# A change to a kernel

A Trainium2 kernel in raw Bass. Each change is traced through the code before it is run; then its result is given, and at the end why.

## The kernel

This version passes the check below. Parts that the changes do not touch are left out, as marked.

~~~python
from collections import namedtuple
from contextlib import ExitStack
import numpy as np
import concourse.bass as bass
from concourse import mybir
F32 = mybir.dt.float32
ALU = mybir.AluOpType
ACT = mybir.ActivationFunctionType
AX = mybir.AxisListType
P = 128
C = 64
HEADS, HD = 4, 16
WIN = 4
N = WIN * WIN
HID = 256
ROWS = 16
QW = 32
GPS = 4
SLOTS = 8
LAG = 7
PEEL = 16
RELS = (2 * WIN - 1) ** 2
KERNEL = 25
MODES = 128
T = 256
LNUP = 2.0 ** 16
EXP_SET = "natural_log_exp_and_others"
GELU_SET = "gelu_and_others"
Group = namedtuple("Group", "base off")
# ... lines 30 to 62 left out
def swin_then_fourier(nc, x, qkv_wt, qkv_b, v_b, proj_wt, proj_b, logit_scale, cpb_w1t, cpb_b1, cpb_w2t,
                      n1g, n1b, n2g, n2b, fc1_wt, fc1_b, fc2_wt, fc2_b, w_real, w_imag,
                      coords, pick, parity, mean, dft, inverse, average, out, y, mix):
    B, H, W, _ = x.shape
    NS = B * H // ROWS
    G = NS * GPS
    BL1, NCH = out.shape[0], C
    HALF = W // 2
    xr = x.rearrange("b h w c -> (b h) w c")
    yr = y.rearrange("b h c w -> (b h) c w")
    with ExitStack() as ctx:
        def sb(name, cols):
            return ctx.enter_context(nc.sbuf_tensor(name, [P, cols], F32))
        def sem(name):
            return ctx.enter_context(nc.semaphore(name))
        ps = ctx.enter_context(nc.psum_tensor("ps", [P, 8, 512], F32))
        arena = sb("arena", 2 * T * C)
        used = [0]
        def carve(cols):
            a = used[0]
            used[0] += cols
            assert used[0] <= 2 * T * C
            return arena[:, a:a + cols]
# ... lines 86 to 91 left out
        wpe = carve(2 * C).rearrange("p (e n) -> p e n", e=2)
# ... lines 93 to 95 left out
        par = carve(4)
        g1, o1, g2, o2, be1, be2 = (carve(1) for _ in range(6))
# ... lines 98 to 107 left out
        xin = carve(4 * P).rearrange("p (s n) -> p s n", s=4)
        xT = carve(4 * P).rearrange("p (s n) -> p s n", s=4)
        xTo = [carve(512) for _ in range(4)]
# ... lines 111 to 121 left out
        vexp = carve(1024).rearrange("p (s h e d) -> p s h e d", s=SLOTS, h=HEADS, e=2)
        oT = carve(512).rearrange("p (a s i) -> p a s i", a=2, i=N)
        sq1, l1, r1, dn1, x1T = (carve(512) for _ in range(5))
        sq2, l2, r2, dn2, yg = (carve(512) for _ in range(5))
        x1o = [carve(512) for _ in range(4)]
        hT = [carve(1024).rearrange("p (a n) -> p a n", a=2) for _ in range(2)]
        ystripe = [sb(f"ystripe{i}", ROWS * HALF)[:, :].rearrange("p (r q n) -> p r q n", r=ROWS, q=GPS)
                   for i in range(2)]
        NB = 4
# ... lines 131 to 138 left out
        M = ps[:, 0:2, :]
        S = ps[:, 2, :]
        PV = ps[:, 3:5, 0:256]
        V1, V2 = ps[:, 2, :], ps[:, 7, :]
        D1, H2, TR = ps[:, 5, :], ps[:, 6, :], ps[:, 7, :]
        consts, made, set_up = sem("consts"), sem("made"), sem("set_up")
        made_id, wts = sem("made_id"), sem("wts")
        x_in, y_out = sem("x_in"), sem("y_out")
        xT_ps, qkvA_ps, qkvB_ps, S_ps, pvA_ps, pvB_ps, proj_ps = (
            sem(n + "_ps") for n in ("xT", "qkvA", "qkvB", "S", "pvA", "pvB", "proj"))
        var1_ps, var2_ps, fc1a_ps, fc1b_ps, fc2a_ps, fc2b_ps = (
            sem(n + "_ps") for n in ("var1", "var2", "fc1a", "fc1b", "fc2a", "fc2b"))
        xT_sb, squared, logged, rooted, exped, oT_sb = (
            sem(n) for n in ("xT_sb", "squared", "logged", "rooted", "exped", "oT_sb"))
        sq1_sb, l1_sb, r1_sb, sq2_sb, l2_sb, r2_sb = (
            sem(n + "_sb") for n in ("sq1", "l1", "r1", "sq2", "l2", "r2"))
        gelu0, gelu1 = sem("gelu0"), sem("gelu1")
        qkvA_sb, qkvB_sb, summed, clamped, kT_sb, qT_sb = (
            sem(n) for n in ("qkvA_sb", "qkvB_sb", "summed", "clamped", "kT_sb", "qT_sb"))
        biased, maxed, prob_sum, prob_rec, pT_sb = (
            sem(n) for n in ("biased", "maxed", "prob_sum", "prob_rec", "pT_sb"))
        dn1_sb, x1_sb, dn2_sb = sem("dn1_sb"), sem("x1_sb"), sem("dn2_sb")
        xo_sb, v0_sb, v1_sb, scaled, kn_sb, qe_sb = (
            sem(n) for n in ("xo_sb", "v0_sb", "v1_sb", "scaled", "kn_sb", "qe_sb"))
        shifted, probs, x1o_sb, yg_sb, y_sb = (
            sem(n) for n in ("shifted", "probs", "x1o_sb", "yg_sb", "y_sb"))
        w_in = [sem("w_in0"), sem("w_in1")]
        v_ps, v_sb, m_ps, m_sb = sem("v_ps"), sem("v_sb"), sem("m_ps"), sem("m_sb")
        m_out = [sem(f"m_out{i}") for i in range(NB)]
        ch_in = [sem(f"ch_in{i}") for i in range(NB)]
        o_ps, o_act, o_dve, rows_out = sem("o_ps"), sem("o_act"), sem("o_dve"), sem("rows_out")
        def there(g):
            return not isinstance(g.base, int) or 0 <= g.base + g.off < G
        def need(eng, s, g, per=1):
            if there(g):
                assert isinstance(g.base, int) or PEEL + g.off >= 0
                eng.wait_ge(s, g.base * per + (g.off + 1) * per)
        def after(eng, *users):
            for s, g in users:
                if there(g):
                    need(eng, s, g)
                    return
        def before(g, n=1):
            return Group(g.base, g.off - n)
        def ring(g, n):
            return (g.off + (g.base if isinstance(g.base, int) else 0)) % n
        def over_groups(eng, step, unroll):
            for i in range(PEEL):
                step(i, 0)
            with eng.Fori(PEEL, G, unroll) as s:
                for k in range(unroll):
                    step(s, k)
            for i in range(G, G + LAG):
                step(i, 0)
        def ago(s, k):
            return [Group(s, k - d) for d in range(LAG + 2)]
        def by_token(t):
            return t.rearrange("p (s n e) -> p s n e", s=4, e=2)
        def windowed(t):
            return t.rearrange("p (s e n) -> p s n e", s=4, e=2)
        consts_in = 16 * 41
        block = ctx.enter_context(nc.Block())
        @block.sync
        def _(sp):
            n = [0]
            def const(dst, src):
                n[0] += 1
                sp.dma_start(dst, src).then_inc(consts, 16)
            sp.wait_ge(set_up, 5)
            for a in range(2):
                const(wqkv[a * C:a * C + C, :], qkv_wt)
# ... lines 210 to 235 left out
            def mix_loads(c2, j, first):
                if not first:
                    sp.wait_ge(v_ps, c2 * 2 + (j - 1))
                sp.dma_start(wri[j][:, 0:P], w_real[bass.ds(c2 * 2 + j, 1)].rearrange("a m k -> (a m) k")).then_inc(w_in[j], 16)
                sp.dma_start(wri[j][:, P:2 * P], w_imag[bass.ds(c2 * 2 + j, 1)].rearrange("a m k -> (a m) k")).then_inc(w_in[j], 16)
            def mix_store(c2, j):
                sp.wait_ge(m_sb, c2 * 2 + j + 1)
                sp.dma_start(mix[bass.ds(c2 * 2 + j, 1)].rearrange("a p n -> (a p) n"), amat[j][:, :]).then_inc(m_out[j], 16)
            mix_loads(0, 0, True)
            mix_loads(0, 1, True)
# ... lines 246 to 252 left out
            def load_x(s, q, g):
                need(sp, xT_ps, before(g))
                for a in range(2):
                    src = xr[bass.ds(s * ROWS, ROWS)][:, a * HALF + q * QW:a * HALF + q * QW + QW, :]
                    src = src.rearrange("r (p e j) c -> p e r j c", e=2, j=WIN)
                    for p in range(4):
                        for e in range(2):
                            sp.dma_start(xin[e:P:2, p, a * C:a * C + C], src[p, e]).then_inc(x_in, 16)
            def store_y(s, h):
                need(sp, y_sb, h)
                for a in range(2):
                    sp.dma_start(
                        yr[bass.ds(s * ROWS, ROWS), :, a * HALF:(a + 1) * HALF].rearrange("r c n -> c r n"),
                        ystripe[ring(h, 8) // GPS][a * C:(a + 1) * C].rearrange("p r q n -> p r (q n)")).then_inc(y_out, 16)
            for i in range(G + 8 if G < 24 else 16):
                if i < G:
                    load_x(i // GPS, i % GPS, Group(i, 0))
                if i % GPS == 1 and i >= 9:
                    store_y((i - 9) // GPS, Group(i - 9, GPS - 1))
            with sp.Fori(2, NS // 2) as d:
                for k in range(8):
                    load_x(d * 2 + k // GPS, k % GPS, Group(d * 8, k))
                    if k % GPS == 1:
                        store_y(d * 2 + (k // GPS - 2), Group(d * 8, k - 9 + GPS - 1))
            for i in range(G, G + 8):
                if i % GPS == 1:
                    store_y((i - 9) // GPS, Group(i - 9, GPS - 1))
            sp.wait_ge(y_out, 32 * NS)
            for j in range(2):
                sp.wait_ge(m_out[j], 16 * (NCH // 2))
            def channel_in(b, cq, j, before):
                if before is not None:
                    sp.wait_ge(o_ps, before)
                c = cq * NB + j
                sp.dma_start(amat[j][:, :], mix[bass.ds(c, 1)].rearrange("a p n -> (a p) n")).then_inc(ch_in[j], 16)
                sp.dma_start(xch[j][:, :].rearrange("p (k n) -> p k n", k=2),
                             y[b].rearrange("(k t) c n -> t k c n", k=2)[:, :, bass.ds(c, 1), :].rearrange("t k c n -> t k (c n)")).then_inc(ch_in[j], 16)
# ... lines 290 to 296 left out
        def _(pe):
# ... lines 298 to 321 left out
            def mix_step2(c2, j, first):
                pe.wait_ge(v_sb, c2 * 2 + j + 1)
                if not first:
                    pe.wait_ge(m_sb, c2 * 2 + (j - 1))
                for k in range(2):
                    for r in range(2):
                        ins = mm(ps[:, j, k * T:(k + 1) * T], vri[j][:, r * T + k * P:r * T + (k + 1) * P],
                                 invm[:, r * T:(r + 1) * T], start=(r == 0), stop=(r == 1))
                ins.then_inc(m_ps, 1)
            for j in range(2):
                mix_step(0, j, True)
# ... lines 333 to 343 left out
            def step(s, k):
                i0, i1, i2, i3, i4, i5, i6, i7, i8 = ago(s, k)
                def turn_x(g):
                    if there(g):
                        need(pe, x_in, g, 16 * 16)
                        after(pe, (l2_sb, i7), (xT_sb, before(g)))
                        for p in range(4):
                            ins = pe.transpose(TR[:, p * P:(p + 1) * P], xin[:, p, :], ident)
                        ins.then_inc(xT_ps, 1)
                def project_qkv(g, pp, done):
                    if there(g):
                        if pp == 0:
                            need(pe, xT_sb, g)
                            after(pe, (gelu0, i5), (gelu1, i6), (qkvB_sb, before(g)))
                        else:
                            need(pe, qkvA_sb, g)
                        for pl in range(2):
                            for a in range(2):
                                ins = mm(M[:, a, pl * 256:pl * 256 + 3 * C], xT[a * C:a * C + C, 2 * pp + pl, :],
                                         wqkv[a * C:a * C + C, :], start=True, stop=True, tile_position=(a * C, 0))
                        ins.then_inc(done, 1)
                def scores(g):
                    if there(g):
                        need(pe, qT_sb, g)
                        need(pe, kT_sb, g)
                        after(pe, (l1_sb, i5), (biased, before(g)))
                        for sl in range(SLOTS):
                            for q in range(2):
                                for e in range(2):
                                    c0 = sl * 64 + q * 32
                                    for cg in range(4):
                                        r = slice(32 * cg, 32 * cg + 32)
                                        ins = mm(S[r, c0 + e:c0 + 32:2], qT[r, sl, q, e:64:2],
                                                 kT[r, sl, q, e:32:2], start=True, stop=True,
                                                 tile_position=(32 * cg, 32 * cg))
                        ins.then_inc(S_ps, 1)
                def weighted(g, d, done):
                    if there(g):
                        if d == 0:
                            need(pe, pT_sb, g)
                            need(pe, v0_sb, g)
                            need(pe, v1_sb, g)
                            need(pe, oT_sb, before(g))
                        else:
                            need(pe, pvA_ps, g)
                        for sl in range(SLOTS):
                            c0 = (sl // 2 % 2 * 4 + sl // 4 * 2 + sl % 2) * 32 + d * N
                            for h in range(HEADS):
                                for b in range(2):
                                    cg = 2 * b + d
                                    r = slice(32 * cg, 32 * cg + 32)
                                    ins = mm(PV[32 * h:32 * h + 32, b, c0:c0 + N], vexp[r, sl, h, :, :],
                                             pT[r, sl, h // 2, h % 2, :], start=True, stop=True,
                                             tile_position=(32 * cg, 32 * h))
                        ins.then_inc(done, 1)
                def project(g):
                    if there(g):
                        need(pe, oT_sb, g)
                        need(pe, dn1_sb, before(g))
                        d1 = D1.rearrange("p (s i e) -> p s i e", e=2, i=N)
                        for e in range(2):
                            for a in range(2):
                                ins = mm(d1[a * C:a * C + C, :, :, e], wpe[:, e, :], oT[:, a, :, :],
                                         start=True, stop=True, tile_position=(0, a * C))
                        ins.then_inc(proj_ps, 1)
                def variance1(g):
                    if there(g):
                        need(pe, sq1_sb, g)
                        after(pe, (biased, i2), (l1_sb, before(g)))
                        mm(V1, ones, sq1, start=True, stop=True).then_inc(var1_ps, 1)
                def variance2(g):
                    if there(g):
                        need(pe, sq2_sb, g)
                        after(pe, (xT_sb, i0), (l2_sb, before(g)))
                        mm(V2, ones, sq2, start=True, stop=True).then_inc(var2_ps, 1)
                def first_layer(g, kk, done):
                    if there(g):
                        if kk == 0:
                            need(pe, x1_sb, g)
                            after(pe, (gelu1, i6), (qkvB_sb, i1), (gelu0, before(g)))
                        else:
                            after(pe, (qkvB_sb, i1), (gelu0, g))
                        for a in range(2):
                            ins = mm(M[:, a, :], w1[a * C:a * C + C, kk * P:(kk + 1) * P], x1T[a * C:a * C + C, :],
                                     start=True, stop=True, tile_position=(a * C, 0))
                        ins.then_inc(done, 1)
                def second_layer(g, kk, done):
                    if there(g):
                        if kk == 0:
                            need(pe, gelu0, g)
                            need(pe, dn2_sb, before(g))
                        else:
                            need(pe, gelu1, g)
                        for a in range(2):
                            ins = mm(H2[a * C:a * C + C, :], w2[:, kk, :], hT[kk][:, a, :],
                                     start=(kk == 0), stop=(kk == 1), tile_position=(0, a * C))
                        ins.then_inc(done, 1)
                weighted(i4, 0, pvA_ps)
                turn_x(i0)
                first_layer(i6, 1, fc1b_ps)
                weighted(i4, 1, pvB_ps)
                second_layer(i6, 0, fc2a_ps)
                second_layer(i6, 1, fc2b_ps)
                first_layer(i5, 0, fc1a_ps)
                scores(i2)
                project(i4)
                project_qkv(i0, 0, qkvA_ps)
                variance2(i6)
                variance1(i4)
                project_qkv(i0, 1, qkvB_ps)
            over_groups(pe, step, 1)
            def channel(b, cq, j, first):
                pe.wait_ge(ch_in[j], cq * 32 + (b * (NCH // NB) + 1) * 32)
                if not first:
                    pe.wait_ge(o_dve if j % 2 else o_act, cq * 2 + (b * (NCH // 2) + j // 2 - 1))
                for k in range(2):
                    for r in range(2):
                        ins = mm(ps[:, j, k * T:(k + 1) * T], amat[j][:, r * T + k * P:r * T + (k + 1) * P],
                                 xch[j][:, r * T:(r + 1) * T], start=(r == 0), stop=(r == 1))
                ins.then_inc(o_ps, 1)
            for b in range(BL1):
                for j in range(NB):
# ... lines 466 to 470 left out
        def _(act):
# ... lines 472 to 477 left out
            def mix_step(c2, j, first):
                act.wait_ge(v_ps, c2 * 2 + j + 1)
                if not first:
                    act.wait_ge(m_ps, c2 * 2 + (j - 1))
                f(vri[j][:, :], mmb[j], ACT.Copy).then_inc(v_sb, 1)
            for j in range(2):
                mix_step(0, j, True)
# ... lines 485 to 487 left out
            def step(s, k):
                i0, i1, i2, i3, i4, i5, i6, i7, i8 = ago(s, k)
                def keep_x(g):
                    if there(g):
                        need(act, xT_ps, g)
                        need(act, qkvB_ps, before(g))
                        need(act, xo_sb, before(g))
                        f(xT.rearrange("p s n -> p (s n)"), TR, ACT.Copy).then_inc(xT_sb, 1)
                def square(g):
                    if there(g):
                        need(act, qkvB_sb, g)
                        need(act, summed, before(g))
                        f(sq, qkv[ring(g, 4)][:, 0:2].rearrange("p w s n -> p (w s n)"), ACT.Square).then_inc(squared, 1)
                def log_norm(g):
                    if there(g):
                        need(act, clamped, g)
                        f(lss, ssc[ring(g, 2)], ACT.Ln, scale=LNUP).then_inc(logged, 1)
                def root_norm(g):
                    if there(g):
                        need(act, logged, g)
                        need(act, qe_sb, before(g, 2))
                        need(act, kn_sb, before(g, 2))
                        f(rn[ring(g, 2)].rearrange("p w s h -> p (w s h)"), lss, ACT.Exp, scale=-0.5, bias=up)\
                            .then_inc(rooted, 1)
                def exponent(g):
                    if there(g):
                        need(act, shifted, g)
                        f(prob[ring(g, 2)], prob[ring(g, 2)], ACT.Exp).then_inc(exped, 1)
                def keep_o(g):
                    if there(g):
                        need(act, pvB_ps, g)
                        need(act, proj_ps, before(g))
                        f(oT.rearrange("p a (s b j) i -> p b (a s) (j i)", b=2, j=2),
                          PV.rearrange("p b (s n) -> p b s n", n=32), ACT.Copy).then_inc(oT_sb, 1)
                def square1(g):
                    if there(g):
                        need(act, proj_ps, g)
                        need(act, var1_ps, before(g))
                        f(sq1, D1, ACT.Square, bias=be1).then_inc(sq1_sb, 1)
                def log1(g):
                    if there(g):
                        need(act, var1_ps, g)
                        f(l1, V1, ACT.Ln, bias=eps).then_inc(l1_sb, 1)
                def root1(g):
                    if there(g):
                        need(act, l1_sb, g)
                        need(act, dn1_sb, before(g))
                        f(r1, l1, ACT.Exp, scale=-0.5).then_inc(r1_sb, 1)
                def square2(g):
                    if there(g):
                        need(act, fc2b_ps, g)
                        need(act, var2_ps, before(g))
                        f(sq2, H2, ACT.Square, bias=be2).then_inc(sq2_sb, 1)
                def log2(g):
                    if there(g):
                        need(act, var2_ps, g)
                        f(l2, V2, ACT.Ln, bias=eps).then_inc(l2_sb, 1)
                def root2(g):
                    if there(g):
                        need(act, l2_sb, g)
                        need(act, dn2_sb, before(g))
                        f(r2, l2, ACT.Exp, scale=-0.5).then_inc(r2_sb, 1)
                def gelu(g, kk, ready, free, done):
                    if there(g):
                        need(act, ready, g)
                        need(act, free, before(g))
                        f(hT[kk], M, ACT.Gelu, bias=b1[:, kk:kk + 1]).then_inc(done, 1)
                act.preload_act_table_set(EXP_SET)
                log_norm(i2)
                square1(i5)
                root_norm(i2)
                log2(i7)
                root2(i7)
                log1(i5)
                exponent(i3)
                root1(i5)
                act.preload_act_table_set(GELU_SET)
                gelu(i6, 1, fc1b_ps, fc2b_ps, gelu1)
                keep_o(i4)
                square(i1)
                square2(i6)
                gelu(i5, 0, fc1a_ps, fc2a_ps, gelu0)
                keep_x(i0)
            over_groups(act, step, 4)
            def put(b, cq, j):
                act.wait_ge(o_ps, cq * NB + (b * NCH + j + 1))
                f(orow[:, :, :, bass.ds(cq * NB + j, 1)].rearrange("p k n c -> p (k n) c"),
                  ps[:, j, :].unsqueeze(2), ACT.Copy).then_inc(o_act, 1)
            act.wait_ge(y_out, 32 * NS)
            for b in range(BL1):
                if b:
                    act.wait_ge(rows_out, 64 * b)
# ... lines 580 to 591 left out
        def _(dve):
# ... lines 593 to 598 left out
            dve.wait_ge(consts, consts_in)
            dve.tensor_reduce(rsum[:, 0:1], wp, AX.X, ALU.add).then_inc(wts, 1)
            dve.tensor_reduce(rsum[0:C + 1, 1:2], wpb[0:C + 1, 0:C], AX.X, ALU.add).then_inc(wts, 1)
            dve.tensor_reduce(rsum[:, 2:4], w2, AX.X, ALU.add).then_inc(wts, 1)
# ... lines 603 to 643 left out
            def step(s, k):
                i0, i1, i2, i3, i4, i5, i6, i7, i8 = ago(s, k)
                def qkv_out(g, pp, ready, done):
                    if there(g):
                        need(dve, ready, g)
                        if pp == 0:
                            need(dve, v1_sb, before(g, 4))
                        tt(qkv[ring(g, 4)][:, :, 4 * pp:4 * pp + 4, :].rearrange("p w s n -> p s w n"),
                           M.rearrange("p a (s n) -> p (a s) n", s=2)[:, :, 0:3 * C].rearrange("p s (w n) -> p s w n", w=3),
                           bqkv.rearrange("p (w n) -> p w n", w=3).unsqueeze(1).to_broadcast([P, 4, 3, C]),
                           ALU.add).then_inc(done, 1)
                def sum_squares(g):
                    if there(g):
                        need(dve, squared, g)
                        dve.tensor_reduce(ss, sq.rearrange("p (n d) -> p n d", d=HD), AX.X, ALU.add).then_inc(summed, 1)
                def clamp(g):
                    if there(g):
                        need(dve, summed, g)
                        need(dve, logged, before(g, 2))
                        ts(ssc[ring(g, 2)], ss, 1e-24, None, ALU.max).then_inc(clamped, 1)
                def turn_k(g):
                    if there(g):
                        need(dve, kn_sb, g)
                        need(dve, S_ps, before(g))
                        dve.transpose(kT.rearrange("p s q n -> p (s q n)"), kn).then_inc(kT_sb, 1)
                def turn_q(g):
                    if there(g):
                        need(dve, qe_sb, g)
                        need(dve, S_ps, before(g))
                        dve.transpose(qT.rearrange("p s q n -> p (s q n)"), qe).then_inc(qT_sb, 1)
                def bias(g):
                    if there(g):
                        need(dve, S_ps, g)
                        tt(prob[ring(g, 2)].rearrange("p (s n) -> p s n", s=SLOTS), S.rearrange("p (s n) -> p s n", s=SLOTS),
                           relb.rearrange("p q m e -> p (q m e)").unsqueeze(1).to_broadcast([P, SLOTS, 64]),
                           ALU.add).then_inc(biased, 1)
                def maximum(g):
                    if there(g):
                        need(dve, biased, g)
                        need(dve, shifted, before(g))
                        dve.tensor_reduce(mx.rearrange("p (n e) -> p n e", e=2), prob[ring(g, 2)].rearrange("p (n m e) -> p n e m", m=N, e=2), AX.X, ALU.max)\
                            .then_inc(maxed, 1)
                def sum_prob(g):
                    if there(g):
                        need(dve, exped, g)
                        dve.tensor_reduce(sm.rearrange("p (n e) -> p n e", e=2), prob[ring(g, 2)].rearrange("p (n m e) -> p n e m", m=N, e=2), AX.X, ALU.add)\
                            .then_inc(prob_sum, 1)
                def invert(g):
                    if there(g):
                        need(dve, prob_sum, g)
                        need(dve, probs, before(g))
                        dve.reciprocal(rs, sm).then_inc(prob_rec, 1)
                def turn_prob(g):
                    if there(g):
                        need(dve, probs, g)
                        need(dve, pvB_ps, before(g))
                        dve.transpose(pT.rearrange("p s q h i -> p (s q h i)"), prob[ring(g, 2)]).then_inc(pT_sb, 1)
                def normed1(g):
                    if there(g):
                        need(dve, r1_sb, g)
                        stt(dn1, D1, be1, r1, ALU.add, ALU.mult).then_inc(dn1_sb, 1)
                def add1(g):
                    if there(g):
                        need(dve, dn1_sb, g)
                        need(dve, xo_sb, g)
                        need(dve, fc1b_ps, before(g))
                        need(dve, x1o_sb, before(g))
                        stt(x1T, dn1, g1, xTo[ring(g, 4)], ALU.mult, ALU.add).then_inc(x1_sb, 1)
                def normed2(g):
                    if there(g):
                        need(dve, r2_sb, g)
                        need(dve, yg_sb, before(g))
                        stt(dn2, H2, be2, r2, ALU.add, ALU.mult).then_inc(dn2_sb, 1)
                turn_k(i2)
                normed1(i5)
                add1(i5)
                sum_prob(i3)
                turn_q(i2)
                sum_squares(i1)
                invert(i3)
                clamp(i1)
                bias(i2)
                maximum(i2)
                qkv_out(i0, 0, qkvA_ps, qkvA_sb)
                turn_prob(i3)
                qkv_out(i0, 1, qkvB_ps, qkvB_sb)
                normed2(i6)
            over_groups(dve, step, 4)
            def put(b, cq, j):
                dve.wait_ge(o_ps, cq * NB + (b * NCH + j + 1))
                dve.tensor_copy(orow[:, :, :, bass.ds(cq * NB + j, 1)].rearrange("p k n c -> p (k n) c"),
                                ps[:, j, :].unsqueeze(2)).then_inc(o_dve, 1)
            dve.wait_ge(y_out, 32 * NS)
            for b in range(BL1):
                if b:
                    dve.wait_ge(rows_out, 64 * b)
                with dve.Fori(0, NCH // NB) as cq:
                    for j in (1, 3):
                        put(b, cq, j)
        @block.gpsimd
        def _(pool):
            tt, ts = pool.tensor_tensor, pool.tensor_scalar
            pool.memset(ident, 0.0).then_inc(made_id, 1)
            pool.wait_ge(made_id, 1)
            pool.affine_select(out=ident, in_=ident, compare_op=ALU.not_equal, fill=1.0, base=0,
                               pattern=[[-1, P]], channel_multiplier=1).then_inc(made_id, 1)
            pool.memset(qe, 0.0).then_inc(made_id, 1)
            pool.wait_ge(made_id, 3)
            pool.wait_ge(consts, consts_in)
            pool.wait_ge(set_up, 15)
            def step(s, k):
                i0, i1, i2, i3, i4, i5, i6, i7, i8 = ago(s, k)
                def add_o1(g):
                    if there(g):
                        need(pool, xT_sb, g)
                        need(pool, x1_sb, before(g, 4))
                        ts(xTo[ring(g, 4)], xT.rearrange("p s n -> p (s n)"), o1, None, ALU.add).then_inc(xo_sb, 1)
                def expand_v(g):
                    if there(g):
                        need(pool, qkvB_sb, g)
                        need(pool, pvB_ps, before(g))
                        for e, done in ((0, v0_sb), (1, v1_sb)):
                            ts(vexp.rearrange("p s h e d -> p (s h) e d")[:, :, e, :],
                               qkv[ring(g, 4)][:, 2].rearrange("p s (h d) -> p (s h) d", h=HEADS),
                               par[:, e:e + 1], None, ALU.mult).then_inc(done, 1)
                def scale_norm(g):
                    if there(g):
                        need(pool, rooted, g)
                        r = rn[ring(g, 2)][:, 0]
                        tt(r, r, scale.unsqueeze(1).to_broadcast([P, SLOTS, HEADS]), ALU.mult).then_inc(scaled, 1)
                def norm_k(g):
                    if there(g):
                        need(pool, rooted, g)
                        need(pool, kT_sb, before(g))
                        tt(kn.rearrange("p (n d) -> p n d", d=HD),
                           qkv[ring(g, 4)][:, 1].rearrange("p s (h d) -> p (s h) d", d=HD),
                           rn[ring(g, 2)][:, 1].rearrange("p s h -> p (s h)").unsqueeze(2).to_broadcast([P, 32, HD]),
                           ALU.mult).then_inc(kn_sb, 1)
                def norm_q(g):
                    if there(g):
                        need(pool, scaled, g)
                        need(pool, qT_sb, before(g))
                        tt(bass.AP(tensor=qe.tensor, offset=qe.offset, ap=[qe.ap[0], [64, 16], [48, 2], [1, HD]]),
                           qkv[ring(g, 4)][:, 0].rearrange("p s (q h d) -> p (s q) h d", q=2, h=2),
                           rn[ring(g, 2)][:, 0].rearrange("p s (q h) -> p (s q) h", q=2).unsqueeze(3).to_broadcast([P, 16, 2, HD]),
                           ALU.mult).then_inc(qe_sb, 1)
                def shift(g):
                    if there(g):
                        need(pool, maxed, g)
                        pr = prob[ring(g, 2)].rearrange("p (n m e) -> p n m e", m=N, e=2)
                        tt(pr, pr, mx.rearrange("p (n e) -> p n e", e=2).unsqueeze(2).to_broadcast([P, N, N, 2]), ALU.subtract).then_inc(shifted, 1)
                def divide(g):
                    if there(g):
                        need(pool, prob_rec, g)
                        pr = prob[ring(g, 2)].rearrange("p (n m e) -> p n m e", m=N, e=2)
                        tt(pr, pr, rs.rearrange("p (n e) -> p n e", e=2).unsqueeze(2).to_broadcast([P, N, N, 2]), ALU.mult).then_inc(probs, 1)
                def add_o2(g):
                    if there(g):
                        need(pool, x1_sb, g)
                        need(pool, y_sb, before(g, 4))
                        ts(windowed(x1o[ring(g, 4)]), by_token(x1T), o2, None, ALU.add).then_inc(x1o_sb, 1)
                def gain2(g):
                    if there(g):
                        need(pool, dn2_sb, g)
                        need(pool, y_sb, before(g))
                        ts(windowed(yg), by_token(dn2), g2, None, ALU.mult).then_inc(yg_sb, 1)
                def add2(g):
                    if there(g):
                        need(pool, yg_sb, g)
                        need(pool, x1o_sb, g)
                        r = ring(g, 8)
                        if r % GPS == 0:
                            old = Group(g.base, g.off - 8)
                            if there(old):
                                pool.wait_ge(y_out, old.base * 8 + (old.off * 8 + 32))
                        v = "p (n r j) -> p n r j"
                        tt(ystripe[r // GPS][:, :, r % GPS, :].rearrange("p r (n j) -> p n r j", j=WIN),
                           yg.rearrange(v, r=ROWS, j=WIN), x1o[ring(g, 4)].rearrange(v, r=ROWS, j=WIN),
                           ALU.add).then_inc(y_sb, 1)
                add_o1(i1)
                expand_v(i3)
                divide(i3)
                shift(i2)
                add_o2(i5)
                norm_k(i1)
                gain2(i6)
                scale_norm(i1)
                norm_q(i1)
                add2(i6)
            over_groups(pool, step, 8)
def arrays_of(inputs):
    L0, L1 = "L0_conv_", "L1_conv_"
    t = lambda n: np.ascontiguousarray(np.asarray(inputs[L0 + n]).T)
    row = lambda n: np.asarray(inputs[L0 + n]).reshape(1, -1)
    cols = lambda n: np.ascontiguousarray(np.asarray(inputs[L0 + n]).reshape(-1, P).T)
    a = {"x": np.asarray(inputs["x"]), "qkv_wt": t("qkv_w"), "qkv_b": row("qkv_b"),
         "v_b": np.asarray(inputs[L0 + "qkv_b"])[2 * C:].reshape(-1, 1), "proj_wt": t("proj_w"),
         "proj_b": row("proj_b"), "logit_scale": np.asarray(inputs[L0 + "logit_scale"]).reshape(-1),
         "cpb_w1t": t("cpb_w1"), "cpb_b1": cols("cpb_b1"), "cpb_w2t": t("cpb_w2"),
         "n1g": row("norm1_g"), "n1b": row("norm1_b"), "n2g": row("norm2_g"), "n2b": row("norm2_b"),
         "fc1_wt": t("fc1_w"), "fc1_b": cols("fc1_b"), "fc2_wt": t("fc2_w"), "fc2_b": np.asarray(inputs[L0 + "fc2_b"]).reshape(-1, 1),
         "w_real": np.asarray(inputs[L1 + "w_real"]), "w_imag": np.asarray(inputs[L1 + "w_imag"])}
    a.update(shape_constants())
    return a
def kernel(**inputs):
# ... lines 849 to 852 left out
    for name, a in arrays_of(inputs).items():
        arrays[f"in_{name}"] = a
        args.append(nc.dram_tensor(f"in_{name}", a.shape, F32, kind="ExternalInput").ap())
    shape = tuple(inputs["x"].shape)
    args.append(nc.dram_tensor("out", shape, F32, kind="ExternalOutput").ap())
    b, h, w, c = shape
    args.append(nc.dram_tensor("y", (b, h, c, w), F32, kind="Internal").ap())
    args.append(nc.dram_tensor("mix", (C, P, 2 * T), F32, kind="Internal").ap())
# ... lines 861 to 864 left out
~~~

## The check

Each version is built for the chip and then run in the instruction-level simulator with its race detector on. The run must end, and the outputs must be finite and agree with the reference within bounds. A version can fail by a data race, a semaphore race, a deadlock, NaN or inf, wrong values, a read of memory that it has not written, or a refusal by the build. The simulator fills memory that was never written with NaN and refuses most reads of bytes that still belong to an earlier tile.

## Change 1, to the kernel above

~~~diff
--- before.py
+++ after.py
@@ -139,7 +139,7 @@
         M = ps[:, 0:2, :]
         S = ps[:, 2, :]
         PV = ps[:, 3:5, 0:256]
-        V1, V2 = ps[:, 2, :], ps[:, 7, :]
+        V1, V2 = ps[:, 2, :], ps[:, 3, :]
         D1, H2, TR = ps[:, 5, :], ps[:, 6, :], ps[:, 7, :]
         consts, made, set_up = sem("consts"), sem("made"), sem("set_up")
         made_id, wts = sem("made_id"), sem("wts")
@@ -162,6 +162,7 @@
             sem(n) for n in ("xo_sb", "v0_sb", "v1_sb", "scaled", "kn_sb", "qe_sb"))
         shifted, probs, x1o_sb, yg_sb, y_sb = (
             sem(n) for n in ("shifted", "probs", "x1o_sb", "yg_sb", "y_sb"))
+        passed = sem("passed")
         w_in = [sem("w_in0"), sem("w_in1")]
         v_ps, v_sb, m_ps, m_sb = sem("v_ps"), sem("v_sb"), sem("m_ps"), sem("m_sb")
         m_out = [sem(f"m_out{i}") for i in range(NB)]
@@ -178,6 +179,8 @@
                 if there(g):
                     need(eng, s, g)
                     return
+        def settled(eng):
+            eng.sem_inc(passed, 1)
         def before(g, n=1):
             return Group(g.base, g.off - n)
         def ring(g, n):
@@ -192,10 +195,6 @@
                 step(i, 0)
         def ago(s, k):
             return [Group(s, k - d) for d in range(LAG + 2)]
-        def by_token(t):
-            return t.rearrange("p (s n e) -> p s n e", s=4, e=2)
-        def windowed(t):
-            return t.rearrange("p (s e n) -> p s n e", s=4, e=2)
         consts_in = 16 * 41
         block = ctx.enter_context(nc.Block())
         @block.sync
@@ -254,29 +253,25 @@
                 need(sp, xT_ps, before(g))
                 for a in range(2):
                     src = xr[bass.ds(s * ROWS, ROWS)][:, a * HALF + q * QW:a * HALF + q * QW + QW, :]
-                    src = src.rearrange("r (p e j) c -> p e r j c", e=2, j=WIN)
                     for p in range(4):
-                        for e in range(2):
-                            sp.dma_start(xin[e:P:2, p, a * C:a * C + C], src[p, e]).then_inc(x_in, 16)
+                        sp.dma_start(xin[:, p, a * C:a * C + C], src[:, p * 8:p * 8 + 8, :]).then_inc(x_in, 16)
             def store_y(s, h):
                 need(sp, y_sb, h)
                 for a in range(2):
                     sp.dma_start(
                         yr[bass.ds(s * ROWS, ROWS), :, a * HALF:(a + 1) * HALF].rearrange("r c n -> c r n"),
                         ystripe[ring(h, 8) // GPS][a * C:(a + 1) * C].rearrange("p r q n -> p r (q n)")).then_inc(y_out, 16)
-            for i in range(G + 8 if G < 24 else 16):
-                if i < G:
-                    load_x(i // GPS, i % GPS, Group(i, 0))
-                if i % GPS == 1 and i >= 9:
-                    store_y((i - 9) // GPS, Group(i - 9, GPS - 1))
+            for i in range(PEEL):
+                load_x(i // GPS, i % GPS, Group(i, 0))
+                if i % GPS == 0 and i >= 12:
+                    store_y((i - 12) // GPS, Group(i - 12, GPS - 1))
             with sp.Fori(2, NS // 2) as d:
                 for k in range(8):
                     load_x(d * 2 + k // GPS, k % GPS, Group(d * 8, k))
-                    if k % GPS == 1:
-                        store_y(d * 2 + (k // GPS - 2), Group(d * 8, k - 9 + GPS - 1))
-            for i in range(G, G + 8):
-                if i % GPS == 1:
-                    store_y((i - 9) // GPS, Group(i - 9, GPS - 1))
+                    if k % GPS == 0:
+                        store_y(d * 2 + (k // GPS - 3), Group(d * 8, k - 12 + GPS - 1))
+            for i in range(G, G + 9, GPS):
+                store_y((i - 12) // GPS, Group(i - 12, GPS - 1))
             sp.wait_ge(y_out, 32 * NS)
             for j in range(2):
                 sp.wait_ge(m_out[j], 16 * (NCH // 2))
@@ -345,8 +340,8 @@
                 i0, i1, i2, i3, i4, i5, i6, i7, i8 = ago(s, k)
                 def turn_x(g):
                     if there(g):
-                        need(pe, x_in, g, 16 * 16)
-                        after(pe, (l2_sb, i7), (xT_sb, before(g)))
+                        need(pe, x_in, g, 16 * 8)
+                        need(pe, xT_sb, before(g))
                         for p in range(4):
                             ins = pe.transpose(TR[:, p * P:(p + 1) * P], xin[:, p, :], ident)
                         ins.then_inc(xT_ps, 1)
@@ -354,7 +349,7 @@
                     if there(g):
                         if pp == 0:
                             need(pe, xT_sb, g)
-                            after(pe, (gelu0, i5), (gelu1, i6), (qkvB_sb, before(g)))
+                            after(pe, (gelu1, i5), (qkvB_sb, before(g)))
                         else:
                             need(pe, qkvA_sb, g)
                         for pl in range(2):
@@ -362,12 +357,14 @@
                                 ins = mm(M[:, a, pl * 256:pl * 256 + 3 * C], xT[a * C:a * C + C, 2 * pp + pl, :],
                                          wqkv[a * C:a * C + C, :], start=True, stop=True, tile_position=(a * C, 0))
                         ins.then_inc(done, 1)
-                def scores(g):
-                    if there(g):
-                        need(pe, qT_sb, g)
-                        need(pe, kT_sb, g)
-                        after(pe, (l1_sb, i5), (biased, before(g)))
-                        for sl in range(SLOTS):
+                def scores(g, part):
+                    if there(g):
+                        if part == 0:
+                            need(pe, qT_sb, g)
+                            need(pe, kT_sb, g)
+                            after(pe, (l1_sb, i5), (biased, before(g)))
+                            settled(pe)
+                        for sl in range(part * 4, part * 4 + 4):
                             for q in range(2):
                                 for e in range(2):
                                     c0 = sl * 64 + q * 32
@@ -376,16 +373,18 @@
                                         ins = mm(S[r, c0 + e:c0 + 32:2], qT[r, sl, q, e:64:2],
                                                  kT[r, sl, q, e:32:2], start=True, stop=True,
                                                  tile_position=(32 * cg, 32 * cg))
-                        ins.then_inc(S_ps, 1)
+                        if part == 1:
+                            ins.then_inc(S_ps, 1)
                 def weighted(g, d, done):
                     if there(g):
                         if d == 0:
                             need(pe, pT_sb, g)
                             need(pe, v0_sb, g)
                             need(pe, v1_sb, g)
-                            need(pe, oT_sb, before(g))
+                            after(pe, (l2_sb, i6), (oT_sb, before(g)))
                         else:
                             need(pe, pvA_ps, g)
+                        settled(pe)
                         for sl in range(SLOTS):
                             c0 = (sl // 2 % 2 * 4 + sl // 4 * 2 + sl % 2) * 32 + d * N
                             for h in range(HEADS):
@@ -400,10 +399,10 @@
                     if there(g):
                         need(pe, oT_sb, g)
                         need(pe, dn1_sb, before(g))
-                        d1 = D1.rearrange("p (s i e) -> p s i e", e=2, i=N)
+                        d1 = D1.rearrange("p (s e n) -> p s e n", s=4, e=2)
                         for e in range(2):
                             for a in range(2):
-                                ins = mm(d1[a * C:a * C + C, :, :, e], wpe[:, e, :], oT[:, a, :, :],
+                                ins = mm(d1[a * C:a * C + C, :, e, :], wpe[:, e, :], oT[:, a, :, :],
                                          start=True, stop=True, tile_position=(0, a * C))
                         ins.then_inc(proj_ps, 1)
                 def variance1(g):
@@ -414,15 +413,15 @@
                 def variance2(g):
                     if there(g):
                         need(pe, sq2_sb, g)
-                        after(pe, (xT_sb, i0), (l2_sb, before(g)))
+                        after(pe, (oT_sb, i4), (l2_sb, before(g)))
                         mm(V2, ones, sq2, start=True, stop=True).then_inc(var2_ps, 1)
                 def first_layer(g, kk, done):
                     if there(g):
                         if kk == 0:
                             need(pe, x1_sb, g)
-                            after(pe, (gelu1, i6), (qkvB_sb, i1), (gelu0, before(g)))
+                            after(pe, (qkvB_sb, i1), (gelu1, before(g)))
                         else:
-                            after(pe, (qkvB_sb, i1), (gelu0, g))
+                            need(pe, gelu0, g)
                         for a in range(2):
                             ins = mm(M[:, a, :], w1[a * C:a * C + C, kk * P:(kk + 1) * P], x1T[a * C:a * C + C, :],
                                      start=True, stop=True, tile_position=(a * C, 0))
@@ -438,19 +437,20 @@
                             ins = mm(H2[a * C:a * C + C, :], w2[:, kk, :], hT[kk][:, a, :],
                                      start=(kk == 0), stop=(kk == 1), tile_position=(0, a * C))
                         ins.then_inc(done, 1)
-                weighted(i4, 0, pvA_ps)
+                second_layer(i6, 0, fc2a_ps)
                 turn_x(i0)
-                first_layer(i6, 1, fc1b_ps)
-                weighted(i4, 1, pvB_ps)
-                second_layer(i6, 0, fc2a_ps)
                 second_layer(i6, 1, fc2b_ps)
                 first_layer(i5, 0, fc1a_ps)
-                scores(i2)
                 project(i4)
+                scores(i2, 0)
+                first_layer(i5, 1, fc1b_ps)
+                scores(i2, 1)
+                variance2(i6)
                 project_qkv(i0, 0, qkvA_ps)
-                variance2(i6)
                 variance1(i4)
+                weighted(i3, 0, pvA_ps)
                 project_qkv(i0, 1, qkvB_ps)
+                weighted(i3, 1, pvB_ps)
             over_groups(pe, step, 1)
             def channel(b, cq, j, first):
                 pe.wait_ge(ch_in[j], cq * 32 + (b * (NCH // NB) + 1) * 32)
@@ -492,7 +492,8 @@
                         need(act, xT_ps, g)
                         need(act, qkvB_ps, before(g))
                         need(act, xo_sb, before(g))
-                        f(xT.rearrange("p s n -> p (s n)"), TR, ACT.Copy).then_inc(xT_sb, 1)
+                        f(xT.rearrange("p s (n j e) -> p (s n) j e", j=WIN, e=2),
+                          TR.rearrange("p (n e j) -> p n j e", e=2, j=WIN), ACT.Copy).then_inc(xT_sb, 1)
                 def square(g):
                     if there(g):
                         need(act, qkvB_sb, g)
@@ -553,21 +554,21 @@
                         need(act, free, before(g))
                         f(hT[kk], M, ACT.Gelu, bias=b1[:, kk:kk + 1]).then_inc(done, 1)
                 act.preload_act_table_set(EXP_SET)
+                log2(i7)
                 log_norm(i2)
-                square1(i5)
+                root2(i7)
                 root_norm(i2)
-                log2(i7)
-                root2(i7)
                 log1(i5)
+                root1(i5)
+                square(i1)
                 exponent(i3)
-                root1(i5)
                 act.preload_act_table_set(GELU_SET)
-                gelu(i6, 1, fc1b_ps, fc2b_ps, gelu1)
                 keep_o(i4)
-                square(i1)
+                gelu(i5, 0, fc1a_ps, fc2a_ps, gelu0)
+                square1(i4)
                 square2(i6)
-                gelu(i5, 0, fc1a_ps, fc2a_ps, gelu0)
                 keep_x(i0)
+                gelu(i5, 1, fc1b_ps, fc2b_ps, gelu1)
             over_groups(act, step, 4)
             def put(b, cq, j):
                 act.wait_ge(o_ps, cq * NB + (b * NCH + j + 1))
@@ -712,22 +713,27 @@
                 def normed2(g):
                     if there(g):
                         need(dve, r2_sb, g)
-                        need(dve, yg_sb, before(g))
                         stt(dn2, H2, be2, r2, ALU.add, ALU.mult).then_inc(dn2_sb, 1)
-                turn_k(i2)
-                normed1(i5)
-                add1(i5)
-                sum_prob(i3)
-                turn_q(i2)
-                sum_squares(i1)
-                invert(i3)
+                def gain2(g):
+                    if there(g):
+                        need(dve, dn2_sb, g)
+                        need(dve, y_sb, before(g))
+                        ts(yg, dn2, g2, None, ALU.mult).then_inc(yg_sb, 1)
+                bias(i2)
+                turn_prob(i3)
                 clamp(i1)
-                bias(i2)
                 maximum(i2)
                 qkv_out(i0, 0, qkvA_ps, qkvA_sb)
-                turn_prob(i3)
+                normed2(i6)
                 qkv_out(i0, 1, qkvB_ps, qkvB_sb)
-                normed2(i6)
+                normed1(i4)
+                add1(i4)
+                turn_q(i1)
+                turn_k(i1)
+                gain2(i6)
+                sum_prob(i2)
+                invert(i2)
+                sum_squares(i0)
             over_groups(dve, step, 4)
             def put(b, cq, j):
                 dve.wait_ge(o_ps, cq * NB + (b * NCH + j + 1))
@@ -742,7 +748,7 @@
                         put(b, cq, j)
         @block.gpsimd
         def _(pool):
-            tt, ts = pool.tensor_tensor, pool.tensor_scalar
+            tt = pool.tensor_tensor
             pool.memset(ident, 0.0).then_inc(made_id, 1)
             pool.wait_ge(made_id, 1)
             pool.affine_select(out=ident, in_=ident, compare_op=ALU.not_equal, fill=1.0, base=0,
@@ -757,15 +763,17 @@
                     if there(g):
                         need(pool, xT_sb, g)
                         need(pool, x1_sb, before(g, 4))
-                        ts(xTo[ring(g, 4)], xT.rearrange("p s n -> p (s n)"), o1, None, ALU.add).then_inc(xo_sb, 1)
+                        tt(xTo[ring(g, 4)].rearrange("p (s e n) -> p s e n", s=4, e=2),
+                           xT.rearrange("p s (n e) -> p s e n", e=2),
+                           o1.unsqueeze(2).unsqueeze(3).to_broadcast([P, 4, 2, C]), ALU.add).then_inc(xo_sb, 1)
                 def expand_v(g):
                     if there(g):
                         need(pool, qkvB_sb, g)
                         need(pool, pvB_ps, before(g))
                         for e, done in ((0, v0_sb), (1, v1_sb)):
-                            ts(vexp.rearrange("p s h e d -> p (s h) e d")[:, :, e, :],
+                            tt(vexp.rearrange("p s h e d -> p (s h) e d")[:, :, e, :],
                                qkv[ring(g, 4)][:, 2].rearrange("p s (h d) -> p (s h) d", h=HEADS),
-                               par[:, e:e + 1], None, ALU.mult).then_inc(done, 1)
+                               par[:, e:e + 1].unsqueeze(2).to_broadcast([P, 32, HD]), ALU.mult).then_inc(done, 1)
                 def scale_norm(g):
                     if there(g):
                         need(pool, rooted, g)
@@ -801,12 +809,7 @@
                     if there(g):
                         need(pool, x1_sb, g)
                         need(pool, y_sb, before(g, 4))
-                        ts(windowed(x1o[ring(g, 4)]), by_token(x1T), o2, None, ALU.add).then_inc(x1o_sb, 1)
-                def gain2(g):
-                    if there(g):
-                        need(pool, dn2_sb, g)
-                        need(pool, y_sb, before(g))
-                        ts(windowed(yg), by_token(dn2), g2, None, ALU.mult).then_inc(yg_sb, 1)
+                        tt(x1o[ring(g, 4)], x1T, o2.to_broadcast([P, 512]), ALU.add).then_inc(x1o_sb, 1)
                 def add2(g):
                     if there(g):
                         need(pool, yg_sb, g)
@@ -820,16 +823,15 @@
                         tt(ystripe[r // GPS][:, :, r % GPS, :].rearrange("p r (n j) -> p n r j", j=WIN),
                            yg.rearrange(v, r=ROWS, j=WIN), x1o[ring(g, 4)].rearrange(v, r=ROWS, j=WIN),
                            ALU.add).then_inc(y_sb, 1)
-                add_o1(i1)
-                expand_v(i3)
-                divide(i3)
-                shift(i2)
                 add_o2(i5)
                 norm_k(i1)
-                gain2(i6)
                 scale_norm(i1)
+                shift(i2)
                 norm_q(i1)
+                add_o1(i0)
+                expand_v(i2)
                 add2(i6)
+                divide(i2)
             over_groups(pool, step, 8)
 def arrays_of(inputs):
     L0, L1 = "L0_conv_", "L1_conv_"
~~~

### Trace

1. The diff, hunk by hunk.
- V2 moves from bank 7 to bank 3, which PV also uses. V1 stays in bank 2 with S.
- `passed` and `settled` are new. `by_token` and `windowed` go.
- `load_x`: 8 DMAs a group instead of 16, in row order. The `store_y` schedule moves from `i-9` to `i-12`.
- PE: the `turn_x`, `project_qkv`, `weighted`, `variance2` and `first_layer` waits change. `scores` is split in two, D1 is viewed as (s e n), the order changes, and `weighted` runs on i3.
- ACT: `keep_x` permutes, and the order changes.
- DVE: takes `gain2`, with a new order. `turn_q`/`turn_k` move to i1, `sum_prob`/`invert` to i2, `sum_squares` to i0, `normed1`/`add1` to i4.
- Pool: `ts` becomes `tt` with broadcasts, with a new order.

2. Input layout. Partition r*8+e*4+j of `xin[:, p, ...]` receives row r, column p*8+e*4+j, which is 16*8=128 rows. TR then has columns (n e j), n=(p r), 64 values. `keep_x` writes xT column r*8+j*2+e. The old load put (r,j) of parity e on partition (r*4+j)*2+e, the same place. The old DMA also paired a [64,64] side with a [16,4,64] side, so the flattening style is not new. x_in per group is 2*4*16=128 and the wait is `16 * 8` per group. Load g+1 waits `xT_ps` of g, so no increments of a later group mix in.

3. Token layout downstream. oT holds 256 columns per a, flat (s n). The old D1 index was 2*flat+e; the new one is s*128+e*64+n with flat=s*64+n. `add_o1` writes xTo as (s e n) from xT (s, n, e), so `add1` pairs dn1 and xTo correctly. x1T, H2, dn2, yg and x1o are all windowed now, and `add2` reads (n r j) with n=8, as before. Does the matmul accept out [64,4,64] against moving [128,16,16]? Both stream 256 elements at three dimensions or fewer. The body of `mm` and the builder's shape test are not printed, so this stays a small risk.

4. New operands. `o1` is [P,1], and two unsqueezes give [P,1,1,1], broadcast to [P,4,2,64]. The `par` slice goes to [P,32,16], matching vexp's [P,32,16]. `o2` goes to [P,512]. All are SBUF, so Pool may read them. `gain2` on DVE takes a [P,1] scalar; yg and dn2 are SBUF. `ts` still exists on DVE (`clamp` uses it). No printed Pool line still uses `ts`, `by_token` or `windowed`.

5. Bank 3 at middle step t. `variance2(i6)` writes V2 after `oT_sb` of i4. The last PV writer is step t-1's `weighted(i3)`, group t-4, which is this i4, so `keep_o` has read it. `weighted(i3, 0)` waits `l2_sb` of i6, so V2 has been read. At t<6 i6 is absent and `oT_sb` of before(g) is awaited. At t=G+4 i4 is absent, but `project` at t=G+3 already waited for `oT_sb` of G-1. Both readers, `log2` and `keep_o`, are ACT. Ordered throughout.

6. Bank 2. `scores(i2, 0)` waits `l1_sb` of i5; that group's V1 was written at t-1 after `biased` of t-3. `variance1(i4)` waits `biased` of i2. S_ps is incremented only on part 1's last matmul, and the Trainium skill's TensorE page says matmuls complete in program order, so part 0 is covered. The early case t<5 uses `biased` of before(g).

7. Banks 0 and 1. `first_layer(i5,0)` waits `qkvB_sb` of i1, part 1 waits `gelu0` of the same group, and `project_qkv(i0,0)` waits `gelu1` of i5. In the tail, where i1 is absent, `gelu1` of before(g) is awaited. Bank 7 now has only TR, guarded by `xT_sb` of before(g). H2's group in bank 6 stays open across `turn_x`, which writes bank 7 and so clears no bit of bank 6.

8. Do waits on later ACT work close a cycle? DVE step t `normed2(i6)` needs ACT step t+1 `root2`. Ahead of that: `log2` (PE step t `variance2`) and `log_norm` (`clamped` t-1, which DVE issues before `normed2`). ACT finishing step t needs `fc1b_ps` of t-5 and `xo_sb` of t-1, both available. PE's `weighted(i3,0)` needs the same `log2`, `pT_sb` of t-3 (DVE, earlier in its step) and `v1_sb` of t-3 (Pool step t-1). It stands before `project_qkv(i0,1)`, on which none of those depend. Open.

9. DVE continued: `normed1(i4)` needs ACT t+1 `root1`, before which stand `root_norm` (kn, qe of t-3) and `log1` (`variance1` of step t). `add1(i4)` needs `x1o_sb` of t-5, Pool's first item. `turn_q(i1)` needs Pool's `norm_q`, behind `shift(i2)`, whose `maxed` comes earlier on DVE. `sum_prob(i2)` needs ACT t+1 `exponent`, behind `square` of group t, whose `qkvB_sb` precedes it. `sum_squares(i0)` needs that `square`. Pool's `add_o1(i0)` needs `x1_sb` of t-4, from this step's `add1`; that needed only Pool's first item. No cycle. The last trip, t=G+6, has ACT `log2`/`root2` of G-1, which DVE at G+5 awaits; LAG=7 supplies it.

10. Removed wait: `normed2` no longer waits `yg_sb`. Does dn2 get overwritten while being read? The reader `gain2` is now DVE, earlier in its strict FIFO, and the write follows it there; `sum_prob` over sm behind `invert` has the same write-after-read shape. yg itself is guarded by `need(dve, y_sb, before(g))`.

11. Other reuse. qkv ring 4: `v1_sb` of t-4 comes after Pool's norms of that group, and `squared` was awaited by DVE. kT/qT wait S_ps of t-2. ss: `clamp(i1)` reads before `sum_squares(i0)` writes. x1T waits `fc1b_ps` and `x1o_sb` of the previous group. xTo waits `x1_sb` four back. prob: `bias(i2)` follows step t-1's `turn_prob` of t-4. pT and vexp wait `pvB_ps` of the previous group.

12. Stores. i=12 stores stripe 0 on y_sb of 3. The loop at d=2,k=0 stores stripe 1, h=7, ring 7, buffer 1; k=4 stores stripe 2, buffer 0. The tail i=G, G+4, G+8 stores the last three. Pool's add2 for g≥8 waits for the stripe of g-8, issued at SP i=g+4, whose own wait is y_sb of g-5. No lock. Could stripe s+1's increments meet the wait for stripe s? It is now issued at i=g+8 against g+5 before, so that overlap narrows on unchanged wait values.

13. `settled` increments a semaphore that nothing waits on, three times a group; it orders nothing and blocks nothing.

14. Weighing: no fault was found. The riskiest new access is V2 in bank 3, closed by `after(pe, (oT_sb, i4), ...)` and `after(pe, (l2_sb, i6), ...)`. What remains is the builder's view of the project shapes and of `sem_inc`. The forecast is a pass.

Verdict before the run: it passes the check (chance of passing: 85 in 100).

### Result

The version failed with a semaphore race.

~~~text
SemaphoreRace: Pool (I-10223) waits for semaphore $106 y_out >= 4032, which can be met by SP (I-689) (incremented it to 4016), SP (I-690) (incremented it to 4032) and also by SP (I-692) (incremented it to 4048), SP (I-693) (incremented it to 4064): on hardware the wait may pass after either.
~~~

## Trying a fix

In `add2`, Pool waits `y_out >= 4032` = 32 * 126, so stripes 0 to 125 are stored. SP I-689 and I-690 (to 4016, 4032) are stripe 125; I-692 and I-693 (to 4048, 4064) are stripe 126, which needs only `y_sb` of Pool's preceding group and so is not ordered after the wait. In the loop, a load queued behind each store, its `x_in` and then `xT_ps` order the next store after the earlier increments. The line `for i in range(G, G + 9, GPS):` puts 125 and 126 together after the last load; the old schedule stored 125 before the last loads. A repair can order 126's increments after 125's: SP can wait for the earlier stripes' full count before each tail store, which keeps the new schedule. The other `y_out` waits count every store.

~~~diff
--- before.py
+++ after.py
@@ -272,4 +272,5 @@
                         store_y(d * 2 + (k // GPS - 3), Group(d * 8, k - 12 + GPS - 1))
             for i in range(G, G + 9, GPS):
+                sp.wait_ge(y_out, 8 * (i - 12))
                 store_y((i - 12) // GPS, Group(i - 12, GPS - 1))
             sp.wait_ge(y_out, 32 * NS)
~~~

At i = G + 4 the wait is 8 * (G - 8), which is 4032 for G = 512, so stripe 126 is issued only after the increments Pool counts. The waits at G and G + 8 ask for 4000 and 4064, all issued earlier, so SP cannot block itself. Pool's wait needs only stripe 125, so no cycle arises. The remaining risk is a fault in the last groups or in the final values that the early stop hid. Chance of passing: 88 in 100.

The patched version failed with a data race.

~~~text
RaceCondition: Single-core race (core 0)
WRITE(arena) without proper synchronization with prior op READ(arena) which is DVE instruction #7765, but this WRITE is only synchronized with DVE instructions through #7764.
Prior Instruction I-9330 : DVE TensorScalarPtr wait:S[y_sb]>=508 out=[dt.float32@arena_set+25807:[[32768, 128], [1, 512]]] in=[dt.float32@arena_set+25295:[[32768, 128], [1, 512]], dt.float32@arena_set+1368:[[32768, 128], [1, 1]]] op0=AluOpType.mult reverse0=False op1=AluOpType.bypass reverse1=False apply_transpose=False is_tensor_scalar_addr=False is_scalar_tensor_tensor=False is_tensor_tensor_scan=False negate_second_output=False  update:S[yg_sb]++1
[cut]
~~~

### A second try, on top of the first

The first fault is gone: no semaphore race is reported, and a data race that it hid shows. The prior read, I-9330, waits `y_sb` >= 508 and increments `yg_sb`, so it is `gain2` of group 508, reading dn2. The writing instruction is cut; it is likely `normed2` of group 509, next on DVE at step 515, where for G = 512 everything before it is absent. Trace step 10 trusted queue order. Earlier, `invert(i2)` follows `gain2(i6)` and waits DVE's own `prob_sum`, which covers that read; at step 514 i2 is 512, so no such wait remains. The change removed `need(dve, yg_sb, before(g))` from `normed2`. A repair can wait for that completion; this line gives it on every trip. The other DVE buffers keep a covering wait in the tail.

~~~diff
--- before.py
+++ after.py
@@ -715,4 +715,5 @@
                     if there(g):
                         need(dve, r2_sb, g)
+                        need(dve, yg_sb, before(g))
                         stt(dn2, H2, be2, r2, ALU.add, ALU.mult).then_inc(dn2_sb, 1)
                 def gain2(g):
~~~

`normed2` of group g now waits until `gain2` of g-1 has completed, so dn2 is read before it is rewritten, in the tail too. That `gain2` stands one step earlier in DVE's own queue and needs only `y_sb` of the group before it, so no cycle is added. dn1 stays covered: `root1` follows a gelu that needed `x1_sb` of the previous group. A further hidden fault in the last steps or wrong values remain possible. Chance of passing: 89 in 100.

The patched version passed the check.

The run confirms both parts together, on the simulator and not on a chip; the first part alone failed, and the second was not run alone. They cure both faults. The waits at G and G + 8 are not needed for Pool's count, and SP gives up the overlap of its tail stores. Forecast 2 says of `gain2` that it "needs only `y_sb` of the group before it"; it also needs `dn2_sb` of its own group. The first try's "The other `y_out` waits count every store" holds only for the waits for `32 * NS`; Pool's earlier waits in `add2` count fewer stores and rest on the loads between the stores. G = 512 rests on shapes that are not printed.

## Why change 1 failed

The deciding rule: an increment that a wait for at least a count does not include is safe if ordered after that wait or after the increments it includes. A chip can be harmed. The Trainium skill's DMA page says two in-flight DMAs sharing a semaphore can fill each other's count. Pool could then overwrite `ystripe[1]` while stripe 125 is read from it (corruption not run).

The passing kernel also shared `y_out`, without a wait on it between the stores. What likely protected it is that load 511 waits for `xT_ps` of 510, and so for load 510 to land, which was issued after stripe 125.

The second fault has another rule: between two DVE instructions, as here, the detector asks for a wait or an explicit drain before a buffer is rewritten. `need(dve, yg_sb, before(g))` supplied it directly before the change. No run showed harm from this second fault outside the detector.

The trace in hindsight. Step 12 reached the right place and closed it wrongly. It asked whether a later stripe's increments could meet the wait, then answered "It is now issued at i=g+8 against g+5 before, so that overlap narrows on unchanged wait values." A loop position was taken for an order. The tail calls only `store_y`, whose sole wait is `need(sp, y_sb, h)`, so two stripes can be in flight together. Unchanged wait values prove nothing when the stores that feed them move. The counts in that step (stripe of g-8 at i=g+4, `y_sb` of g-5) hold.

Step 10 saw the removed wait on `yg_sb` and let "strict FIFO" stand for it. Its comparison with `sum_prob` behind `invert` does not carry over: `turn_prob` waits for `probs` of the same group, and so for that `invert`, before the next `sum_prob`. From group 509 on, with G = 512, `normed2` has no such wait before it.

Step 14's "no fault was found" inherits both errors. The bank 3 accesses it ranked riskiest are not what the runs reported, and the patched version keeps them.

To carry over. When a change moves DMA stores that share one counting semaphore, take each wait on it and ask what orders the next store's increments after that wait or after the increments that it counts, above all in a tail without loads. Program distance between two DMAs does not order their increments. When a change removes a wait inside one engine, name the wait that replaces it, in the last trips too.
